# A change to a kernel

A Trainium2 kernel in Tile for eight cores. Each change is traced through the code before it is run; then its result is given, and at the end why.

## The inputs

From the reference program:

~~~python
kernel_name = 'mk_vit_tower_d1_tok_img1024_r4_b172aa'
~~~

The reference program's inputs, by name, type and shape, before any split over the cores:

~~~text
x: bfloat16 [8, 256, 256, 1]
L0_tok_Wa: bfloat16 [1024, 1]
L0_tok_ba: bfloat16 [1]
L0_tok_Wd1: bfloat16 [3072, 3]
L0_tok_bd1: bfloat16 [3]
L0_tok_Wd2: bfloat16 [12288, 3]
L0_tok_bd2: bfloat16 [3]
L0_tok_Wd3: bfloat16 [49152, 3]
L0_tok_bd3: bfloat16 [3]
L0_attn_A: bfloat16 [64]
L0_attn_Wb: bfloat16 [256, 64]
L0_attn_bb: bfloat16 [64]
L0_attn_Wc: bfloat16 [64, 256]
L0_attn_bc: bfloat16 [256]
L0_attn_Wd: bfloat16 [256, 256]
L0_attn_bd: bfloat16 [256]
L0_attn_Wdelta: bfloat16 [256, 64]
L0_attn_bdelta: bfloat16 [64]
L0_ffn_clip_x: bfloat16 [1]
L0_ffn_clip_down: bfloat16 [1]
L0_ffn_w_gate: bfloat16 [704, 256]
L0_ffn_w_up: bfloat16 [704, 256]
L0_ffn_w_down: bfloat16 [256, 704]
~~~

## The kernel

This version passes the check below. Lines that stand in the diff are not repeated here, as marked.

~~~python
import ml_dtypes
import numpy as np
import concourse.bass as bass
from concourse import mybir
from concourse.replica_groups import get_cc_xor_peer_info
BF = mybir.dt.bfloat16
F32 = mybir.dt.float32
I8 = mybir.dt.int8
F16 = mybir.dt.float16
F32R = mybir.dt.float32r
ALU = mybir.AluOpType
# ... lines 12 to 17 stand in the diff
        "x": (ALLC, None, None, None),
        "L0_ffn_w_gate": (ALLC, None),
        "L0_ffn_w_up": (ALLC, None),
        "L0_ffn_w_down": (ALLC, None),
    }
def _consts():
    S = np.zeros((256, 128), np.float32)
    sc = np.zeros((256,), np.float32)
    low = np.zeros((256,), np.float32)
    for base, lvl, high in ((0, 1, 0), (64, 1, 1), (128, 2, 0), (160, 2, 1), (192, 3, 0), (224, 3, 1)):
        w = 1 << lvl
        for i in range(128 // w):
            S[base + i, i * w:(i + 1) * w] = 1.0
            if high:
                S[base + i, i * w + w // 2:(i + 1) * w] = -1.0
            sc[base + i] = 2.0 ** -lvl
            low[base + i] = 1 - high
    c1 = (S * sc[:, None]).T
    salh = np.zeros((128, 2, 256), np.float32)
    sb = np.zeros((128, 2, 128), np.float32)
    for l in range(2):
        s = S[l * 128:(l + 1) * 128]
        lo = low[l * 128:(l + 1) * 128][:, None]
        salh[:, l, :128] = s * lo
        salh[:, l, 128:] = s * (1 - lo)
        sb[:, l] = s
    mask = np.zeros((128, 208), np.float32)
    sel = np.zeros((128, 4, 9), np.float32)
    for p in range(128):
        q = p % 32
        mask[p, q * 3:q * 3 + 3] = 2
        if p < 64 or q < 16:
            mask[p, 96 + q * 3:96 + q * 3 + 3] = 4 if p < 64 else 8
        if 64 <= p < 80:
            mask[p, 192 + p - 64] = 8
        blk = p // 32
        if p >= 64:
            sel[p, 0, 1] = 1
        sel[p, 1, 0 if p < 64 else 2] = 1
        if blk in (1, 3):
            sel[p, 2, 4] = 1
        if blk == 2:
            sel[p, 2, 6] = 1
        sel[p, 3, 3 if blk in (0, 2) else 5] = 1
    bsel = np.zeros((128, 128), np.float32)
    bsel[0, :] = 1
    bsel[1, :64] = 1
    bsel[2, 64:] = 1
    c2 = np.concatenate([salh.reshape(128, 512), sb.reshape(128, 256), mask, np.eye(128, dtype=np.float32), sel.reshape(128, 36), bsel], axis=1)
    return c1.astype(ml_dtypes.bfloat16), c2.astype(np.float16)
def kernel(tc, ins, outs):
    nc = tc.nc
    out = outs[0]
    x = ins["x"]
    c1_np, c2_np = _consts()
    def I(n):
        h = ins[n]
        return h[tuple(slice(None) for _ in h.shape)]
    c1_d = nc.inline_tensor(c1_np, name="haar_fwd")
    c2_d = nc.inline_tensor(c2_np, name="haar_inv")
    id_d = nc.inline_tensor(np.eye(128, dtype=np.float32), name="ident_f32")
    V, A, P, T = nc.vector, nc.scalar, nc.gpsimd, nc.tensor
    with tc.sbuf_pool(name="sb", bufs=1) as sb, tc.psum_pool(name="ps", bufs=1) as ps, tc.manual_schedule():
        def st(shape, dt=F32, name=None):
            return sb.tile(shape, dt, name=name)
        def bank(k, dt=F32, shape=(128, 512), name=None):
            return ps.tile(list(shape), dt, tag=f"bank{k}", name=name or f"bank{k}")
        zz = st([128, 256], BF, "zz")
        V.memset(zz[:], 0.0)
        junk = bank(7, name="junk")
        def fill(n):
            for _ in range(n):
                T.matmul(junk[:, 0:256], lhsT=zz[:, 0:128], rhs=zz[:], start=True, stop=True, skip_group_check=True)
# ... lines 91 to 97 stand in the diff
        nhalf = st([128, 1], F32, "nhalf")
        V.memset(nhalf[:], -0.5)
        P.memset(W23[:].bitcast(F32), 0.0)
        V.memset(W1[0:64, :, 0], 0.0)
        V.memset(Wa[:], 0.0)
        W2 = W23[0:64, :].rearrange("p (R h C n j) -> p R h C n j", R=2, h=2, C=2, j=3)
        W3 = W23[64:128, 0:384].rearrange("p (R h C n j) -> p R h C n j", R=2, h=2, C=2, j=3)
        d3 = I("L0_tok_Wd3").rearrange("(b R i C n) j -> b i R (C n j)", b=3, R=2, i=64, C=2)
        d2 = I("L0_tok_Wd2").rearrange("(b R i C n) j -> b i R (C n j)", b=3, R=2, i=32, C=2)
        d1 = I("L0_tok_Wd1").rearrange("(b R i C n) j -> b i R (C n j)", b=3, R=2, i=16, C=2)
        da = I("L0_tok_Wa").rearrange("(R i C n) o -> i R (C n o)", R=2, i=16, C=2)
        def wdst(w, r0, n, hf):
            return w[r0:r0 + n, :, hf].rearrange("p R C n j -> p R (C n j)")
        C2 = st([128, 512 + 256 + 208 + 128 + 36 + 128], F16, "C2")
        SaLH = C2[:, 0:512]
        Sb = C2[:, 512:768].rearrange("p (l n) -> p l n", l=2)
        maskC = C2[:, 768:976]
        identb = C2[:, 976:1104]
        selC = C2[:, 1104:1140].rearrange("p (k e) -> p k e", k=4)
        bsel = C2[:, 1140:1268]
        brow = st([128, 9], BF, "brow")
        V.memset(brow[:], 0.0)
        V.memset(brow[0:1, 8:9], -1e30)
        Wc = st([128, 256], F32R, "Wc")
        V.memset(Wc[64:128, :].bitcast(F32), 0.0)
        Wg = st([88, 2, 256], BF, "Wg")
        Wdn = st([32, 704], BF, "Wdn")
        clip = st([128, 2], BF, "clip")
        hv = st([64, 3], BF, "hv")
        identf = st([128, 128], F32, "identf")
        Wdb = st([128, 2, 128], F32R, "Wdb")
        Wd = st([128, 2, 256], F32R, "Wd")
        nc.sync.dma_start(out=wdst(W1, 64, 64, 0), in_=d3[0])
        nc.sync.dma_start(out=wdst(W1, 0, 64, 1), in_=d3[1])
        nc.sync.dma_start(out=wdst(W1, 64, 64, 1), in_=d3[2])
        nc.sync.dma_start(out=C2[:], in_=c2_d[:, :])
        nc.sync.dma_start(out=Wa[64:80].rearrange("p R C n -> p R (C n)"), in_=da)
        nc.sync.dma_start(out=brow[0:1, 0:3], in_=I("L0_tok_bd3").unsqueeze(0))
        nc.sync.dma_start(out=brow[1:2, 3:6], in_=I("L0_tok_bd2").unsqueeze(0))
        nc.sync.dma_start(out=brow[2:3, 3:6], in_=I("L0_tok_bd1").unsqueeze(0))
        nc.sync.dma_start(out=brow[0:1, 6:7], in_=I("L0_tok_ba").unsqueeze(0))
        nc.sync.dma_start(out=Wg[:, 0, :], in_=I("L0_ffn_w_gate"))
        nc.sync.dma_start(out=Wg[:, 1, :], in_=I("L0_ffn_w_up"))
        nc.sync.dma_start(out=clip[:, 0:1], in_=I("L0_ffn_clip_x").unsqueeze(0).to_broadcast([128, 1]))
        nc.sync.dma_start(out=clip[:, 1:2], in_=I("L0_ffn_clip_down").unsqueeze(0).to_broadcast([128, 1]))
        nc.sync.dma_start(out=hv[:, 2:3], in_=I("L0_attn_A").unsqueeze(1))
        nc.sync.dma_start(out=hv[:, 0:1], in_=I("L0_attn_bdelta").unsqueeze(1))
        nc.sync.dma_start(out=hv[:, 1:2], in_=I("L0_attn_bb").unsqueeze(1))
        nc.sync.dma_start(out=identf[:], in_=id_d[:, :])
        nc.sync.dma_start(out=Wdn[:], in_=I("L0_ffn_w_down"))
        for (w, d, q) in ((W2, d2, 32), (W3, d1, 16)):
            P.dma_start(out=wdst(w, 32, q, 0), in_=d[0])
            P.dma_start(out=wdst(w, 0, q, 1), in_=d[1])
            P.dma_start(out=wdst(w, 32, q, 1), in_=d[2])
        P.dma_start(out=Wdb[:, :, 0:64], in_=I("L0_attn_Wdelta").rearrange("(k p) h -> p k h", p=128))
        P.dma_start(out=Wdb[:, :, 64:128], in_=I("L0_attn_Wb").rearrange("(k p) h -> p k h", p=128))
        P.dma_start(out=Wd[:], in_=I("L0_attn_Wd").rearrange("(k p) d -> p k d", p=128))
# ... lines 155 to 173 stand in the diff
        WDN = st([128, 6, 256], F16, "WDN")
# ... lines 175 to 186 stand in the diff
                yp = bank(2 * C + R, name="yp")
                T.matmul(yp[:, 0:256], lhsT=X[:, R, C * 128:(C + 1) * 128], rhs=ST[:], start=True, stop=True)
                if R == 0:
                    A.copy(Y[:, C, R], yp[:, 0:256])
                else:
                    V.tensor_copy(Y[:, C, R], yp[:, 0:256])
        fill(1)
        Z1 = st([128, 2, 2, 128], F16, "Z1")
# ... lines 195 to 215 stand in the diff
        V.memset(tm[:, 192:208], 0.0)
        tp = bank(6, name="tp")
        for g in range(4):
            gs = slice(32 * g, 32 * g + 32)
            for b in range(4):
                R, C = b // 2, b % 2
                n0 = 32 * (g % 2)
                T.matmul(tp[gs, 0:96], lhsT=Z1[:, R, C, gs], rhs=W1[:, R, g // 2, C, n0:n0 + 32, :].rearrange("p n j -> p (n j)"),
                         start=(b == 0), stop=(b == 3), tile_position=(0, 32 * g), skip_group_check=True)
        for g in range(4):
            gs = slice(32 * g, 32 * g + 32)
            w = 96 if g < 2 else 48
            for b in range(4):
                R, C = b // 2, b % 2
                o = ((R * 2 + g % 2) * 2 + C) * w
                T.matmul(tp[gs, 96:192], lhsT=Z23[:, R, C, gs], rhs=W23[:, o:o + 96],
                         start=(b == 0), stop=(b == 3), tile_position=(0, 32 * g), skip_group_check=True)
        for b in range(4):
            R, C = b // 2, b % 2
            T.matmul(tp[64:96, 192:208], lhsT=Z23[:, R, C, 64:96], rhs=Wa[:, R, C, :],
# ... lines 236 to 283 stand in the diff
        A.activation(ce[:], cpos[:], ACT.Exp, scale=-1.0)
        sm = st([128, 3], F32, "sm")
        V.tensor_reduce(out=sm[:], in_=ex[:], axis=AX.X, op=ALU.add)
        e4 = st([128, 4, 9], F32, "e4")
        V.tensor_tensor(out=e4[:], in0=ex[:].rearrange("p g s -> p (g s)").unsqueeze(1).to_broadcast([128, 4, 9]), in1=selC, op=ALU.mult)
        sr = st([128, 3], F32, "sr")
        V.reciprocal(sr[:], sm[:])
        hvf = st([64, 3], F32, "hvf")
        V.tensor_copy(hvf[:], hv[:])
        w4 = st([128, 4, 9], F32, "w4")
        V.tensor_tensor(out=w4[:].rearrange("p k (g s) -> p k g s", s=3), in0=e4[:].rearrange("p k (g s) -> p k g s", s=3),
                        in1=sr[:].unsqueeze(1).unsqueeze(3).to_broadcast([128, 4, 3, 3]), op=ALU.mult)
        apos = st([64, 1], F32, "apos")
        A.activation(apos[:], hvf[:, 2:3], ACT.Softplus)
        wt = st([128, 4], F32, "wt")
        V.tensor_reduce(out=wt[:], in_=w4[:], axis=AX.X, op=ALU.add)
        WS = []
        for k, l in ((0, 0), (1, 0), (3, 1), (2, 1)):
# ... lines 302 to 413 stand in the diff
            with tc.collective(replica_groups=GROUPS, shared_outs=[ev[:]], sems=1) as cc:
                inc = cc.remote_dma_broadcast_einops(ev[:], g1[:], remote_sem=cc.sems[0], repeat="R p c -> S p (R c)")
                cc.wait_inc(cc.sems[0], inc, acquire=[ev[:]])
            yield
            s = st([128, 1], F32, "s" + tag)
            V.tensor_reduce(out=s[:], in_=ev[:], axis=AX.X, op=ALU.max)
            inv = st([128, 1], F32, "inv" + tag)
            V.reciprocal(inv[:], s[:])
# ... lines 422 to 520 stand in the diff
                rank = arm.logical % 8
                if rank == 0:
                    cc.wait_entry_barrier(synchronizes=[E[0][:], E[1][:]])
                for R in range(2):
                    if rank:
                        peer = get_cc_xor_peer_info(arm.logical, rank)
                        cc.remote_dma(E[R][:, rank, :], ob[:, R], remote_sem=cc.sems[2 * R + rank // 4], pid=peer.peer_pid, routing_id=peer.peer_routing_id, dma_engine_mask=peer.peer_dma_mask)
                    else:
                        for g, ranks in enumerate((range(1, 4), range(4, 8))):
                            total = sum(bin(get_cc_xor_peer_info(arm.logical ^ r, r).peer_dma_mask).count("1") for r in ranks)
# ... lines 531 to 536 stand in the diff
~~~

## The check

Each version is built for the chip and then run in the instruction-level simulator with its race detector on. The run must end, and the outputs must be finite and agree with the reference within bounds. A version can fail by a data race, a semaphore race, a deadlock, NaN or inf, wrong values, a read of memory that it has not written, or a refusal by the build. The simulator fills memory that was never written with NaN and refuses most reads of bytes that still belong to an earlier tile. Tile gives a tile its slot at its first write; tiles of one tag take their slots in the order in which the code first writes them, while other ready work may be reordered; a deadlock over slots is found when the kernel is built.

## Change 1, to the kernel above

~~~diff
--- before.py
+++ after.py
@@ -12,6 +12,7 @@
 ACT = mybir.ActivationFunctionType
 AX = mybir.AxisListType
 ALLC = ("core_a", "core_b", "hbm")
+MAGIC = 1536.0
 GROUPS = [list(range(8))]
 def input_shard_spec():
     return {
@@ -91,7 +92,7 @@
         X = st([128, 2, 256], BF, "X")
         nc.sync.dma_start(out=X[:], in_=x[0, :, :, 0].rearrange("(r p) c -> p r c", p=128))
         ST = st([128, 256], BF, "ST")
-        P.dma_start(out=ST[:], in_=c1_d[:, :])
+        nc.sync.dma_start(out=ST[:], in_=c1_d[:, :])
         W1 = st([128, 2, 2, 2, 64, 3], BF, "W1")
         W23 = st([128, 768], BF, "W23")
         Wa = st([128, 2, 2, 16], BF, "Wa")
@@ -155,19 +156,20 @@
         P.dma_start(out=Wc[0:64, :], in_=I("L0_attn_Wc"))
         P.dma_start(out=Wc[64:65, :], in_=I("L0_attn_bc").unsqueeze(0))
         P.dma_start(out=Wc[65:66, :], in_=I("L0_attn_bd").unsqueeze(0))
-        ones = st([128, 128], F32, "ones")
-        V.memset(ones[:], 1.0)
-        half = st([128, 128], F32, "half")
-        V.memset(half[:], 0.0)
-        V.memset(half[0:64, 0:64], 1.0)
-        V.memset(half[64:128, 64:128], 1.0)
+        ones = st([128, 128], F32R, "ones")
+        V.memset(ones[:].bitcast(F32), 1.0)
+        half = st([128, 128], F32R, "half")
+        V.memset(half[:].bitcast(F32), 0.0)
+        V.memset(half[0:64, 0:64].bitcast(F32), 1.0)
+        V.memset(half[64:128, 64:128].bitcast(F32), 1.0)
         Z23 = st([128, 2, 2, 128], F16, "Z23")
         V.memset(Z23[:].rearrange("p r c n -> p (r c n)").bitcast(F32), 0.0)
+        Z23r = st([128, 2, 2, 128], F32R, "Z23r")
+        V.memset(Z23r[:].bitcast(F32), 0.0)
         STr = st([128, 256], F32R, "STr")
         V.tensor_copy(STr[:], ST[:])
         warm = st([128, 1], F32, "warm")
         A.activation(warm[:], nhalf[:], ACT.Exp)
-        Z23r = st([128, 2, 2, 128], F32R, "Z23r")
         wgT = st([128, 4, 88], F16, "wgT")
         wdT = st([128, 6, 32], F16, "wdT")
         GU = st([128, 4, 768], F16, "GU")
@@ -175,12 +177,21 @@
         cs = st([64, 257], F32, "cs")
         hT = st([128, 256], F32R, "hT")
         capt = st([64, 256], F32, "capt")
+        cm = st([128, 256], F16, "cm")
+        E = [st([128, 8, 256], BF, f"E{R}") for R in range(2)]
+        cf = st([128, 2], F32, "cf")
+        cge = st([128, 2], F32, "cge")
         P.memset(wdT[64:128, 5, :], 0.0)
         P.memset(GU[:, :, 704:768], 0.0)
         P.memset(cs[:, 0:1], 0.0)
+        P.memset(cm[:], -MAGIC)
         P.memset(hT[64:128, :].bitcast(F32), 1.0)
         P.memset(capt[:], 20.0)
-        fill(8)
+        for R in range(2):
+            P.memset(E[R][:].rearrange("p b c -> p (b c)").bitcast(F32), 0.0)
+        P.tensor_copy(cf[:], clip[:])
+        P.tensor_scalar(out=cge[:], in0=cf[:], scalar1=0.0, scalar2=None, op0=ALU.is_ge)
+        fill(9)
         Y = st([128, 2, 2, 256], F32R, "Y")
         for C in range(2):
             for R in range(2):
@@ -195,21 +206,21 @@
         Z1r = st([128, 2, 2, 128], F32R, "Z1r")
         zp1 = bank(4, name="zp1")
         zp2 = bank(5, name="zp2")
-        for C in range(2):
-            for R in range(2):
-                b = R * 2 + C
-                T.matmul(zp1[:, b * 128:(b + 1) * 128], lhsT=Y[:, C, R, 0:128], rhs=STr[:, 0:128], start=True, stop=True)
-                T.matmul(zp2[:, b * 128:(b + 1) * 128], lhsT=Y[:, C, R, 128:256], rhs=STr[:, 128:256], start=True, stop=True)
+        for zp, o in ((zp1, 0), (zp2, 128)):
+            for C in range(2):
+                for R in range(2):
+                    b = R * 2 + C
+                    T.matmul(zp[:, b * 128:(b + 1) * 128], lhsT=Y[:, C, R, o:o + 128], rhs=STr[:, o:o + 128], start=True, stop=True)
+        fill(1)
         SaLHr = st([128, 512], F32R, "SaLHr")
         zp2v = zp2[:].rearrange("p (r c n) -> p (r c) n", r=2, c=2)
         zhv = Z23[:].rearrange("p r c n -> p (r c) n")
         zrv = Z23r[:].rearrange("p r c n -> p (r c) n")
-        V.memset(Z23r[:].bitcast(F32), 0.0)
         A.copy(Z1[:].rearrange("p r c n -> p (r c n)"), zp1[:])
+        V.tensor_copy(SaLHr[:], SaLH)
         V.tensor_copy(zhv[0:64, :, 0:64], zp2v[0:64, :, 0:64])
         V.tensor_copy(zhv[64:128, :, 64:128], zp2v[64:128, :, 64:128])
         A.copy(Z1r[:].rearrange("p r c n -> p (r c n)"), zp1[:])
-        V.tensor_copy(SaLHr[:], SaLH)
         A.copy(zrv[0:64, :, 0:64], zp2v[0:64, :, 0:64])
         A.copy(zrv[64:128, :, 64:128], zp2v[64:128, :, 64:128])
         tm = st([128, 208], F32, "tm")
@@ -236,48 +247,39 @@
                      start=(b == 0), stop=(b == 3), tile_position=(0, 64), skip_group_check=True)
         V.tensor_tensor(out=tm[:, 0:192], in0=tp[:, 0:192], in1=maskC[:, 0:192], op=ALU.mult)
         V.tensor_tensor(out=tm[64:96, 192:208], in0=tp[64:96, 192:208], in1=maskC[64:96, 192:208], op=ALU.mult)
-        rs = st([128, 7], F32, "rs")
+        rs = st([128, 8], F32R, "rs")
         V.tensor_reduce(out=rs[:, 0:6].rearrange("p (l j) -> p l j", l=2), in_=tm[:, 0:192].rearrange("p (l n j) -> p l j n", l=2, j=3), axis=AX.X, op=ALU.add)
         V.tensor_reduce(out=rs[:, 6:7], in_=tm[:, 192:208], axis=AX.X, op=ALU.add)
         U1 = st([128, 4, 256], F32R, "U1")
         U23 = st([128, 4, 256], F32R, "U23")
-        def inverse_rows(l, Z, U):
+        def inverse_rows(l, Z):
+            ups = []
             for h in range(2):
                 up = bank(2 * l + h, name="up")
                 for q in range(2):
                     b = 2 * h + q
                     T.matmul(up[:, q * 256:(q + 1) * 256], lhsT=Z[:, b // 2, b % 2, :], rhs=SaLHr[:, l * 256:(l + 1) * 256], start=True, stop=True)
-                A.copy(U[:, 2 * h:2 * h + 2].rearrange("p b n -> p (b n)"), up[:])
-        inverse_rows(0, Z1r, U1)
-        wmx = st([88, 2], F32, "wmx")
-        V.tensor_reduce(out=wmx[:], in_=Wg[:], axis=AX.X, op=ALU.max, apply_absolute_value=True)
+                ups.append(up)
+            return ups
+        def evict_rows(ups, U):
+            for h in range(2):
+                A.copy(U[:, 2 * h:2 * h + 2].rearrange("p b n -> p (b n)"), ups[h][:])
         lg = bank(6, name="lg")
+        evict_rows(inverse_rows(0, Z1r), U1)
+        fill(1)
         T.matmul(lg[:, 0:9], lhsT=bsel, rhs=brow[:], start=True, stop=False, skip_group_check=True)
         T.matmul(lg[:, 0:3], lhsT=ones[:], rhs=rs[:, 0:3], start=False, stop=False, skip_group_check=True)
         T.matmul(lg[:, 3:7], lhsT=half[:], rhs=rs[:, 3:7], start=False, stop=True, skip_group_check=True)
-        inverse_rows(1, Z23r, U23)
-        fill(4)
-        cf = st([128, 2], F32, "cf")
-        P.tensor_copy(cf[:], clip[:])
-        cge = st([128, 2], F32, "cge")
-        P.tensor_scalar(out=cge[:], in0=cf[:], scalar1=0.0, scalar2=None, op0=ALU.is_ge)
+        ups = inverse_rows(1, Z23r)
+        fill(10)
         lgv = lg[:, 0:9].rearrange("p (g s) -> p g s", s=3)
         mx = st([128, 3], F32, "mx")
         V.tensor_reduce(out=mx[:], in_=lgv, axis=AX.X, op=ALU.max)
-        winv = st([88, 2], F32, "winv")
-        V.reciprocal(winv[:], wmx[:])
         dl = st([128, 3, 3], F32, "dl")
         V.tensor_tensor(out=dl[:], in0=lgv, in1=mx[:].unsqueeze(2).to_broadcast([128, 3, 3]), op=ALU.subtract)
-        winv127 = st([88, 2], F32, "winv127")
-        V.tensor_scalar(out=winv127[:], in0=winv[:], scalar1=127.0, scalar2=None, op0=ALU.mult)
-        wq = st([88, 2, 256], I8, "wq")
-        wdq = st([88, 2, 256], F16, "wdq")
-        for g in range(2):
-            P.tensor_scalar(out=wq[:, g], in0=Wg[:, g], scalar1=winv127[:, g:g + 1], scalar2=None, op0=ALU.mult)
-        for g in range(2):
-            P.tensor_scalar(out=wdq[:, g], in0=wq[:, g], scalar1=wmx[:, g:g + 1], scalar2=None, op0=ALU.mult)
         ex = st([128, 3, 3], F32, "ex")
         A.activation(ex[:], dl[:], ACT.Exp)
+        evict_rows(ups, U23)
         cpos = st([128, 2], F32, "cpos")
         A.activation(cpos[:], cf[:], ACT.Abs)
         ce = st([128, 2], F32, "ce")
@@ -302,112 +304,110 @@
             w = st([128, 128], F32R, f"WS{k}")
             V.tensor_scalar(out=w[:], in0=Sb[:, l, :], scalar1=wt[:, k:k + 1], scalar2=None, op0=ALU.mult)
             WS.append(w)
+        wmx = st([88, 2], F32, "wmx")
+        V.tensor_reduce(out=wmx[:], in_=Wg[:], axis=AX.X, op=ALU.max, apply_absolute_value=True)
+        winv = st([88, 2], F32, "winv")
+        V.reciprocal(winv[:], wmx[:])
+        wq = st([88, 2, 256], I8, "wq")
+        wdq = st([88, 2, 256], F16, "wdq")
+        for g in range(2):
+            P.tensor_scalar(out=wq[:, g], in0=Wg[:, g], scalar1=winv[:, g:g + 1], scalar2=127.0, op0=ALU.mult, op1=ALU.mult)
+        for g in range(2):
+            P.tensor_scalar(out=wdq[:, g], in0=wq[:, g], scalar1=wmx[:, g:g + 1], scalar2=1.0, op0=ALU.mult, op1=ALU.mult)
         H = [bank(2, shape=(128, 256), name="H0"), bank(3, shape=(128, 256), name="H1")]
         for R in range(2):
             for i, (U, o) in enumerate(((U1, 0), (U1, 128), (U23, 128), (U23, 0))):
                 for C in range(2):
                     T.matmul(H[R][:, C * 128:(C + 1) * 128], lhsT=U[:, R * 2 + C, o:o + 128], rhs=WS[i][:], start=(i == 0 and C == 0), stop=False, skip_group_check=True)
+        fill(8)
+        stats = st([128, 2, 6], F32, "stats")
+        xn = st([128, 2, 256], F32, "xn")
+        mv = st([128, 2, 2, 2], F32, "mv")
+        ve = st([128, 2, 2], F32, "ve")
+        rstd = st([128, 2, 2], F32, "rstd")
+        def moments(n, R):
+            V.bn_stats(stats[:, R], H[R][:])
+            V.bn_aggr(mv[:, n, R], stats[:, R])
+            V.tensor_scalar(out=ve[:, n, R:R + 1], in0=mv[:, n, R, 1:2], scalar1=1e-5, scalar2=None, op0=ALU.add)
+            P.tensor_tensor(out=rstd[:, n, R:R + 1], in0=ve[:, n, R:R + 1], in1=nhalf[:], op=ALU.pow)
+        def norm(R):
+            V.tensor_scalar(out=xn[:, R, :], in0=H[R][:], scalar1=mv[:, 0, R, 0:1], scalar2=rstd[:, 0, R:R + 1], op0=ALU.subtract, op1=ALU.mult)
+        moments(0, 0)
+        moments(0, 1)
+        norm(0)
+        norm(1)
+        identS = st([128, 2, 128], F32, "identS")
+        xnT = st([128, 2, 256], F32R, "xnT")
+        zd, zB = bank(0, shape=(64, 256), name="zd"), bank(1, shape=(64, 256), name="zB")
+        xps = []
+        for R in range(2):
+            xp = bank((4, 6)[R], name="xp")
+            for k in range(2):
+                T.transpose(xp[:, k * 128:(k + 1) * 128], xn[:, R, k * 128:(k + 1) * 128], identf[:])
+            if R == 0:
+                fill(2)
+            xps.append(xp)
         wtp = bank(5, F16, (128, 1024), name="wtp")
         for g in range(2):
             for k in range(2):
                 T.transpose(wtp[:, (g * 2 + k) * 88:(g * 2 + k + 1) * 88], wdq[:, g, k * 128:(k + 1) * 128], identb[0:88, 0:88])
-        fill(6)
-        def layernorm(dst, tag, between=lambda step: None):
-            mv = st([128, 2, 2], F32, "mv" + tag)
-            rstd = st([128, 2], F32, "rstd" + tag)
-            ve = st([128, 2], F32, "ve" + tag)
-            bs = stats
-            def norm(R):
-                V.tensor_scalar(out=dst[:, R, :], in0=H[R][:], scalar1=mv[:, R, 0:1], scalar2=rstd[:, R:R + 1], op0=ALU.subtract, op1=ALU.mult)
-            V.bn_stats(bs[:, 0], H[0][:])
-            between(0)
-            V.bn_aggr(mv[:, 0, :], bs[:, 0])
-            between(1)
-            V.tensor_scalar(out=ve[:, 0:1], in0=mv[:, 0, 1:2], scalar1=1e-5, scalar2=None, op0=ALU.add)
-            P.tensor_tensor(out=rstd[:, 0:1], in0=ve[:, 0:1], in1=nhalf[:], op=ALU.pow)
-            between(2)
-            V.bn_aggr(mv[:, 1, :], bs[:, 1])
-            between(3)
-            V.tensor_scalar(out=ve[:, 1:2], in0=mv[:, 1, 1:2], scalar1=1e-5, scalar2=None, op0=ALU.add)
-            P.tensor_tensor(out=rstd[:, 1:2], in0=ve[:, 1:2], in1=nhalf[:], op=ALU.pow)
-            norm(0)
-            between(4)
-            norm(1)
-        stats = st([128, 2, 6], F32, "stats")
-        xn = st([128, 2, 256], F32, "xn")
+        for R in range(2):
+            A.copy(xnT[:, :, R * 128:(R + 1) * 128], xps[R][:, 0:256].rearrange("p (k t) -> p k t", k=2))
         cd = st([128, 2], F32, "cd")
+        V.tensor_scalar(out=cd[:], in0=ce[:], scalar1=1.0, scalar2=None, op0=ALU.add)
+        cn = st([128, 2], F32, "cn")
+        V.tensor_tensor(out=cn[:], in0=ce[:], in1=cge[:], op=ALU.max)
         crec = st([128, 2], F32, "crec")
-        cn = st([128, 2], F32, "cn")
+        V.reciprocal(crec[:], cd[:])
+        cap = st([64, 1], F32, "cap")
+        V.reciprocal(cap[:], apos[:])
+        anegs = st([64, 1], F32, "anegs")
+        V.tensor_scalar(out=anegs[:], in0=apos[:], scalar1=-1.0, scalar2=None, op0=ALU.mult)
         sig = st([128, 2], F32, "sig")
-        def between(step):
-            if step == 0:
-                V.tensor_scalar(out=cd[:], in0=ce[:], scalar1=1.0, scalar2=None, op0=ALU.add)
-            if step == 1:
-                V.tensor_tensor(out=cn[:], in0=ce[:], in1=cge[:], op=ALU.max)
-            if step == 2:
-                V.bn_stats(stats[:, 1], H[1][:])
-                V.reciprocal(crec[:], cd[:])
-            if step == 3:
-                V.scalar_tensor_tensor(out=sig[:], in0=cn[:], scalar=1.0 / 127.0, in1=crec[:], op0=ALU.mult, op1=ALU.mult)
-            if step == 4:
-                V.tensor_copy(wgT[:].rearrange("p a i -> p (a i)"), wtp[:, 0:352])
-        layernorm(xn, "a", between)
-        identS = st([128, 2, 128], F32, "identS")
-        xnT = st([128, 2, 256], F32R, "xnT")
-        for R in range(2):
-            xp = bank((4, 6)[R], name="xp")
-            for k in range(2):
-                T.transpose(xp[:, k * 128:(k + 1) * 128], xn[:, R, k * 128:(k + 1) * 128], identf[:])
-            A.copy(xnT[:, :, R * 128:(R + 1) * 128], xp[:, 0:256].rearrange("p (k t) -> p k t", k=2))
+        V.scalar_tensor_tensor(out=sig[:], in0=cn[:], scalar=1.0 / 127.0, in1=crec[:], op0=ALU.mult, op1=ALU.mult)
+        V.tensor_scalar(out=capt[:], in0=capt[:], scalar1=cap[:], scalar2=None, op0=ALU.mult)
+        V.tensor_copy(wgT[:].rearrange("p a i -> p (a i)"), wtp[:, 0:352])
         with tc.collective(replica_groups=GROUPS, shared_outs=[GU[:]], sems=1) as cc:
             i1 = cc.remote_dma_broadcast_einops(GU[:, :, 0:704], wgT[:], remote_sem=cc.sems[0], repeat="R p a i -> S p a (R i)")
             cc.wait_inc(cc.sems[0], i1, acquire=[GU[:]])
-        for j in range(2):
-            P.tensor_scalar(out=identS[:, j], in0=identf[:], scalar1=sig[:, j:j + 1], scalar2=None, op0=ALU.mult)
-        anegs = st([64, 1], F32, "anegs")
-        V.tensor_scalar(out=anegs[:], in0=apos[:], scalar1=-1.0, scalar2=None, op0=ALU.mult)
-        cap = st([64, 1], F32, "cap")
-        V.reciprocal(cap[:], apos[:])
-        V.tensor_scalar(out=capt[:], in0=capt[:], scalar1=cap[:], scalar2=None, op0=ALU.mult)
         dmx = st([32, 1], F32, "dmx")
         V.tensor_reduce(out=dmx[:], in_=Wdn[:], axis=AX.X, op=ALU.max, apply_absolute_value=True)
         dinv = st([32, 1], F32, "dinv")
         V.reciprocal(dinv[:], dmx[:])
-        dinv127 = st([32, 1], F32, "dinv127")
-        V.tensor_scalar(out=dinv127[:], in0=dinv[:], scalar1=127.0, scalar2=None, op0=ALU.mult)
-        zd, zB = bank(0, shape=(64, 256), name="zd"), bank(1, shape=(64, 256), name="zB")
-        for h, z in enumerate((zd, zB)):
+        for j in range(2):
+            P.tensor_scalar(out=identS[:, j], in0=identf[:], scalar1=sig[:, j:j + 1], scalar2=1.0, op0=ALU.mult, op1=ALU.mult)
+        dq = st([32, 704], I8, "dq")
+        ddq = st([32, 704], F16, "ddq")
+        P.tensor_scalar(out=dq[:], in0=Wdn[:], scalar1=dinv[:], scalar2=127.0, op0=ALU.mult, op1=ALU.mult)
+        P.tensor_scalar(out=ddq[:], in0=dq[:], scalar1=dmx[:], scalar2=1.0, op0=ALU.mult, op1=ALU.mult)
+        dt_ = st([64, 256], F32, "delta")
+        for R in range(2):
+            rs_ = slice(R * 128, (R + 1) * 128)
             for k in range(2):
-                T.matmul(z[:], lhsT=Wdb[:, k, h * 64:(h + 1) * 64], rhs=xnT[:, k, :], start=(k == 0), stop=(k == 1))
+                T.matmul(zd[:, rs_], lhsT=Wdb[:, k, 0:64], rhs=xnT[:, k, rs_], start=(k == 0 and R == 0), stop=(k == 1), skip_group_check=True)
+            A.activation(dt_[:, rs_], zd[:, rs_], ACT.Softplus, bias=hvf[:, 0:1])
+        for k in range(2):
+            T.matmul(zB[:], lhsT=Wdb[:, k, 64:128], rhs=xnT[:, k, :], start=(k == 0), stop=(k == 1))
         for R in range(2):
             for k in range(2):
                 T.matmul(H[R][:], lhsT=xnT[:, k, R * 128:(R + 1) * 128], rhs=Wd[:, k, :], start=False, stop=False, skip_group_check=True)
-        fill(6)
-        dt_ = st([64, 256], F32, "delta")
-        A.activation(dt_[:], zd[:], ACT.Softplus, bias=hvf[:, 0:1])
-        A.activation(warm[0:64, :], dt_[:, 0:1], ACT.Exp)
+        fill(10)
         V.tensor_tensor_scan(out=cs[:, 1:257], data0=dt_[:], data1=capt[:], initial=0.0, op0=ALU.add, op1=ALU.min)
         df = st([64, 256], F32, "df")
         V.tensor_tensor(out=df[:], in0=cs[:, 1:257], in1=cs[:, 0:256], op=ALU.subtract)
         rr = st([64, 256], F32, "rr")
-        A.activation(rr[:], df[:], ACT.Exp, scale=anegs[:])
         bbar = st([64, 256], F32, "bbar")
         V.scalar_tensor_tensor(out=bbar[:], in0=zB[:], scalar=hvf[:, 1:2], in1=dt_[:], op0=ALU.add, op1=ALU.mult)
-        V.tensor_tensor_scan(out=hT[0:64, :], data0=bbar[:], data1=rr[:], initial=0.0, op0=ALU.add, op1=ALU.mult)
-        for R in range(2):
-            T.matmul(H[R][:], lhsT=hT[:, R * 128:(R + 1) * 128], rhs=Wc[:], start=False, stop=True, skip_group_check=True)
-        dq = st([32, 704], I8, "dq")
-        ddq = st([32, 704], F16, "ddq")
-        A.activation(dq[:], Wdn[:], ACT.Copy, scale=dinv127[:])
-        A.activation(ddq[:], dq[:], ACT.Copy, scale=dmx[:])
-        E = [st([128, 8, 256], BF, f"E{R}") for R in range(2)]
-        for R in range(2):
-            P.memset(E[R][:].rearrange("p b c -> p (b c)").bitcast(F32), 0.0)
-        def global_scale(pm, j, tag, bk, nfill, nfill2):
+        for R in range(2):
+            rs_ = slice(R * 128, (R + 1) * 128)
+            A.activation(rr[:, rs_], df[:, rs_], ACT.Exp, scale=anegs[:])
+            V.tensor_tensor_scan(out=hT[0:64, rs_], data0=bbar[:, rs_], data1=rr[:, rs_], initial=(hT[0:64, 127:128].bitcast(F32) if R else 0.0), op0=ALU.add, op1=ALU.mult)
+            T.matmul(H[R][:], lhsT=hT[:, rs_], rhs=Wc[:], start=False, stop=True, skip_group_check=True)
+            fill(2)
+        def global_scale(pm, j, tag, nfill):
+            tpm = bank(4, name="tpm" + tag)
+            T.matmul(tpm[:, 0:128], lhsT=pm[:].to_broadcast([128, 128]), rhs=identS[:, j], start=True, stop=True)
             fill(nfill)
-            tpm = bank(bk, name="tpm" + tag)
-            T.matmul(tpm[:, 0:128], lhsT=pm[:].to_broadcast([128, 128]), rhs=identS[:, j], start=True, stop=True)
-            fill(nfill2)
             g1 = st([128, 1], F32, "g1" + tag)
             V.tensor_reduce(out=g1[:], in_=tpm[:, 0:128], axis=AX.X, op=ALU.max)
             ev = st([128, 8], F32, "ev" + tag)
@@ -422,99 +422,110 @@
             s127 = st([128, 1], F32, "s127" + tag)
             V.tensor_scalar(out=s127[:], in0=s[:], scalar1=1.0 / 127.0, scalar2=None, op0=ALU.mult)
             yield s127, inv
-        fill(8)
-        xm = st([128, 2, 256], F32, "xm")
-        pm2 = st([128, 2], F32, "pm2")
-        def between2(step):
-            if step == 0:
-                V.bn_stats(stats[:, 1], H[1][:])
-            if step == 4:
-                V.tensor_reduce(out=pm2[:, 0:1], in_=xm[:, 0], axis=AX.X, op=ALU.max, apply_absolute_value=True)
-        layernorm(xm, "b", between2)
+        xc = st([128, 2, 256], F32, "xc")
+        am = st([128, 2], F32, "am")
+        for R in range(2):
+            moments(1, R)
+            A.activation(xc[:, R], H[R][:], ACT.Identity, scale=-1.0, bias=mv[:, 1, R, 0:1])
+        dg = st([128, 2, 128], F32, "dg")
+        for R in range(2):
+            P.tensor_scalar(out=dg[:, R], in0=identf[:], scalar1=rstd[:, 1, R:R + 1], scalar2=-1.0, op0=ALU.mult, op1=ALU.mult)
+        amr = st([128, 1], F32, "amr")
+        pmx = st([128, 1], F32, "pmx")
+        V.tensor_reduce(out=am[:, 0:1], in_=xc[:, 0], axis=AX.X, op=ALU.max, apply_absolute_value=True)
+        V.tensor_reduce(out=am[:, 1:2], in_=xc[:, 1], axis=AX.X, op=ALU.max, apply_absolute_value=True)
+        V.tensor_tensor(out=amr[:], in0=am[:, 0:1], in1=rstd[:, 1, 0:1], op=ALU.mult)
+        V.scalar_tensor_tensor(out=pmx[:], in0=am[:, 1:2], scalar=rstd[:, 1, 1:2], in1=amr[:], op0=ALU.mult, op1=ALU.max)
         h2 = st([128, 2, 256], F32, "h2")
         for R in range(2):
             A.copy(h2[:, R], H[R][:])
         A.activation(warm[:], h2[:, 0, 0:1], ACT.Silu)
-        xt = [bank(5, name="xt0"), bank(6, name="xt1")]
-        V.tensor_reduce(out=pm2[:, 1:2], in_=xm[:, 1], axis=AX.X, op=ALU.max, apply_absolute_value=True)
-        for R in range(2):
-            for k in range(2):
-                T.transpose(xt[k][:, R * 128:(R + 1) * 128], xm[:, R, k * 128:(k + 1) * 128], identf[:])
-        pmx = st([128, 1], F32, "pmx")
-        V.tensor_reduce(out=pmx[:], in_=pm2[:], axis=AX.X, op=ALU.max)
-        gx = global_scale(pmx, 0, "x", 4, 1, 2)
-        next(gx)
-        xts = st([128, 2, 256], F32, "xts")
-        for k in range(2):
-            A.copy(xts[:, k], xt[k][:, 0:256])
         wtd = bank(0, F16, (128, 1024), name="wtd")
         for k in range(6):
             n = 128 if k < 5 else 64
             T.transpose(wtd[0:n, k * 32:(k + 1) * 32], ddq[:, k * 128:k * 128 + n], identb[0:32, 0:32])
-        fill(10)
+        fill(4)
+        gx = global_scale(pmx, 0, "x", 0)
+        next(gx)
+        xt = [bank(5, name="xt0"), bank(6, name="xt1")]
+        for k in range(2):
+            for R in range(2):
+                T.matmul(xt[k][:, R * 128:(R + 1) * 128], lhsT=xc[:, R, k * 128:(k + 1) * 128], rhs=dg[:, R], start=(R == 0), stop=(R == 1), skip_group_check=True)
+        xts = st([128, 2, 256], F32, "xts")
+        for k in range(2):
+            A.copy(xts[:, k], xt[k][:, 0:256])
         V.tensor_copy(wdT[:, 0:5, :].rearrange("p k d -> p (k d)"), wtd[:, 0:160])
         V.tensor_copy(wdT[0:64, 5, :], wtd[0:64, 160:192])
+        gp, up_ = [], []
+        chunks = ((0, 1), (1, 1), (2, 2), (4, 2))
+        for c, (k0, nk) in enumerate(chunks):
+            if nk == 1:
+                bb = bank(c, name=f"gu{c}")
+                gp.append(bb[:, 0:256])
+                up_.append(bb[:, 256:512])
+            else:
+                gp.append(bank((2, 5)[c - 2], name=f"g{c}")[:])
+                up_.append(bank((3, 6)[c - 2], name=f"u{c}")[:])
+        def gateup(c, rhs, first):
+            k0, nk = chunks[c]
+            for dst, a in ((gp[c], 0), (up_[c], 1)):
+                for t in range(nk):
+                    for k in range(2):
+                        T.matmul(dst[:, t * 256:(t + 1) * 256], lhsT=GU[:, a * 2 + k, (k0 + t) * 128:(k0 + t + 1) * 128], rhs=rhs(k),
+                                 start=(first and k == 0 and t == 0 and (nk == 2 or a == 0)), stop=(not first and k == 1), skip_group_check=True)
+        for c in range(4):
+            gateup(c, lambda k: cm[:], True)
         sx, ix = next(gx)
         with tc.collective(replica_groups=GROUPS, shared_outs=[WDN[:]], sems=1) as cc:
             i2 = cc.remote_dma_broadcast_einops(WDN[:], wdT[:], remote_sem=cc.sems[0], repeat="R p k d -> S p k (R d)")
             cc.wait_inc(cc.sems[0], i2, acquire=[WDN[:]])
-        xq8 = [st([128, 256], I8, f"xq8{k}") for k in range(2)]
+        xr = st([128, 2, 256], F16, "xr")
         xq = st([128, 2, 256], F16, "xq")
-        V.tensor_scalar(out=xq8[0][:], in0=xts[:, 0], scalar1=ix[:], scalar2=None, op0=ALU.mult)
-        A.activation(xq8[1][:], xts[:, 1], ACT.Copy, scale=ix[:])
-        V.tensor_copy(xq[:, 0], xq8[0][:])
-        A.copy(xq[:, 1], xq8[1][:])
+        def clamp(dst, src):
+            V.tensor_scalar(out=dst, in0=src, scalar1=MAGIC + 127.0, scalar2=MAGIC - 128.0, op0=ALU.min, op1=ALU.max)
+        V.tensor_scalar(out=xr[:, 0], in0=xts[:, 0], scalar1=ix[:], scalar2=MAGIC, op0=ALU.mult, op1=ALU.add)
+        A.activation(xr[:, 1], xts[:, 1], ACT.Copy, scale=ix[:], bias=MAGIC)
+        clamp(xq[:, 0], xr[:, 0])
+        clamp(xq[:, 1], xr[:, 1])
         hh = st([128, 6, 256], F32, "hh")
-        hm = st([128, 4], F32, "hm")
-        chunks = ((0, 1, 0, 0), (1, 2, 1, 4), (3, 2, 5, 6), (5, 1, 2, 2))
-        def absmax(c):
-            k0, nk = chunks[c][:2]
-            V.tensor_reduce(out=hm[:, c:c + 1], in_=hh[:, k0:k0 + nk, :].rearrange("p t n -> p (t n)"), axis=AX.X, op=ALU.max, apply_absolute_value=True)
-        for c, (k0, nk, bg, bu) in enumerate(chunks):
-            if bg == bu:
-                bb = bank(bg, name=f"gu{c}")
-                gp, upp = bb[:, 0:256], bb[:, 256:512]
-            else:
-                gp, upp = bank(bg, name=f"g{c}")[:], bank(bu, name=f"u{c}")[:]
-            for dst, a in ((gp, 0), (upp, 1)):
-                for t in range(nk):
-                    for k in range(2):
-                        kt = k0 + t
-                        T.matmul(dst[:, t * 256:(t + 1) * 256], lhsT=GU[:, a * 2 + k, kt * 128:(kt + 1) * 128], rhs=xq[:, k, :], start=(k == 0 and t == 0 and (a == 0 or bg != bu)), stop=(k == 1), skip_group_check=True)
+        hm = st([128, 3], F32, "hm")
+        def absmax(j):
+            V.tensor_reduce(out=hm[:, j:j + 1], in_=hh[:, 2 * j:2 * j + 2, :].rearrange("p t n -> p (t n)"), axis=AX.X, op=ALU.max, apply_absolute_value=True)
+        for c, (k0, nk) in enumerate(chunks):
+            gateup(c, lambda k: xq[:, k, :], False)
             sg = st([128, nk * 256], F32, f"sg{c}")
-            A.activation(sg[:], gp, ACT.Silu, scale=sx[:])
-            if c == 3:
-                absmax(1)
-            V.scalar_tensor_tensor(out=hh[:, k0:k0 + nk, :].rearrange("p t n -> p (t n)"), in0=upp, scalar=sx[:], in1=sg[:], op0=ALU.mult, op1=ALU.mult)
-            if c == 0:
-                absmax(0)
-        absmax(2)
-        absmax(3)
+            A.activation(sg[:], gp[c], ACT.Silu, scale=sx[:])
+            V.scalar_tensor_tensor(out=hh[:, k0:k0 + nk, :].rearrange("p t n -> p (t n)"), in0=up_[c], scalar=sx[:], in1=sg[:], op0=ALU.mult, op1=ALU.mult)
+            if c:
+                absmax(c - 1)
         pmh = st([128, 1], F32, "pmh")
         V.tensor_reduce(out=pmh[:], in_=hm[:], axis=AX.X, op=ALU.max)
-        gh = global_scale(pmh, 1, "h", 5, 10, 12)
+        fo = [bank(R, shape=(128, 256), name=f"fo{R}") for R in range(2)]
+        for R in range(2):
+            for kt in range(6):
+                T.matmul(fo[R][:], lhsT=cm[:, 0:128], rhs=WDN[:, kt, :], start=(kt == 0), stop=False, skip_group_check=True)
+        fill(4)
+        gh = global_scale(pmh, 1, "h", 12)
         next(gh)
         sh, ih = next(gh)
-        hq8 = st([128, 6, 256], I8, "hq8")
-        hqb = st([128, 6, 256], F16, "hqb")
-        fo = [bank(R, shape=(128, 256), name=f"fo{R}") for R in range(2)]
-        for a in (0, 2):
-            for kt in (a, a + 1):
-                V.tensor_scalar(out=hq8[:, kt], in0=hh[:, kt], scalar1=ih[:], scalar2=None, op0=ALU.mult)
-            for kt in (a, a + 1):
-                V.tensor_copy(hqb[:, kt], hq8[:, kt])
-        A.activation(hq8[:, 4:6], hh[:, 4:6], ACT.Copy, scale=ih[:])
-        A.copy(hqb[:, 4:6], hq8[:, 4:6])
+        hr = st([128, 6, 256], F16, "hr")
+        hq = st([128, 6, 256], F16, "hq")
+        for R, lo, eng in ((0, 0, V), (0, 3, A), (1, 3, P), (1, 0, V)):
+            r_ = slice(R * 128, (R + 1) * 128)
+            o, i_ = hr[:, lo:lo + 3, r_], hh[:, lo:lo + 3, r_]
+            if eng is A:
+                A.activation(o, i_, ACT.Copy, scale=ih[:], bias=MAGIC)
+            else:
+                eng.tensor_scalar(out=o, in0=i_, scalar1=ih[:], scalar2=MAGIC, op0=ALU.mult, op1=ALU.add)
+            if (R, lo) == (0, 0):
+                clamp(hq[:, 0:3, r_], o)
+            if (R, lo) == (1, 0):
+                clamp(hq[:, 3:6, 0:128], hr[:, 3:6, 0:128])
+                clamp(hq[:, :, r_], hr[:, :, r_])
         ob = st([128, 2, 256], BF, "ob")
-        def down(kt, R, first=False, last=False):
-            T.matmul(fo[R][:], lhsT=hqb[:, kt, R * 128:(R + 1) * 128], rhs=WDN[:, kt, :], start=first, stop=last)
-        for kt in (0, 1, 4, 5):
-            for R in range(2):
-                down(kt, R, first=kt == 0)
-        for R in range(2):
-            down(2, R)
-            down(3, R, last=True)
-        for R in range(2):
+        for R in range(2):
+            for kt in range(6):
+                T.matmul(fo[R][:], lhsT=hq[:, kt, R * 128:(R + 1) * 128], rhs=WDN[:, kt, :], start=False, stop=(kt == 5), skip_group_check=True)
             V.scalar_tensor_tensor(out=ob[:, R], in0=fo[R][:], scalar=sh[:], in1=h2[:, R], op0=ALU.mult, op1=ALU.add)
         with tc.collective(replica_groups=GROUPS, shared_outs=[E[0][:], E[1][:]], sems=4) as cc:
             for arm in tc.SwitchCoreId([mybir.EngineType.Pool], n=128):
@@ -531,6 +542,5 @@
                             cc.wait_inc(cc.sems[2 * R + g], total, acquire=[E[R][:, ranks[0]:ranks[-1] + 1, :]])
         for R in range(2):
             nc.sync.dma_start(out=out[0, R * 128:(R + 1) * 128], in_=ob[:, R])
-        for lo, hi in ((1, 4), (4, 8)):
-            for R in range(2):
+            for lo, hi in ((1, 4), (4, 8)):
                 nc.sync.dma_start(out=out[lo:hi, R * 128:(R + 1) * 128].rearrange("b p c -> p b c"), in_=E[R][:, lo:hi, :])
~~~

### Trace

**Step 1. The hunks in order.**
- `MAGIC = 1536.0` is added.
- The `ST` load moves from the Pool queue to the sync queue.
- `ones` and `half` become F32R, with fills through `bitcast(F32)`. The `Z23r` tile and its memset move earlier.
- New or moved early tiles are `cm` (F16, -1536), `E`, `cf` and `cge`. The fill becomes 9.
- `zp1` is now finished before `zp2` starts (banks 4 and 5), and the `SaLHr` copy moves.
- `rs` goes from F32 width 7 to F32R width 8. `inverse_rows` splits into matmuls and `evict_rows` (banks 0 to 3), and `lg` stays in bank 6.
- Gate/up quantisation moves later and uses two-op `tensor_scalar`.
- Layernorm becomes `moments`/`norm`. `xp` uses banks 4 and 6, and `wtp` uses bank 5.
- `zd` is produced by halves of R, and the scan into `hT` is split in two.
- `xm` gives way to `xc` and `dg`, with `xt` in banks 5 and 6 made by matmul.
- Gate/up and down matmuls are pre-seeded with `cm`. Int8 rounding becomes F16 magic rounding.
- The output DMA loop is nested under one `R` loop.

**Step 2. Early fills.** Does anything read the early tiles before they are written? `cf` is `P.tensor_copy(cf[:], clip[:])`, and `clip` is filled by two sync DMAs issued before it. `cge` reads `cf` on the same partitions, with Tile's dependency on it. `Z23r` is zeroed in full, and `zrv` then overwrites two blocks; no later memset remains to erase them. `E` is zeroed before the final entry barrier that names `E[0]` and `E[1]`. All of these reads have writers.

**Step 3. `zp` order.** Each block b writes 128 columns with `start=True`. Clearing the bank's bits does not clear data, and no block accumulates. The readers `A.copy` and `V.tensor_copy` come after all four blocks of their bank, so the values match the old ones.

**Step 4. Router matmuls.** `lg[:, 0:9]` starts with bsel times brow, then `ones` by `rs[:, 0:3]` and `half` by `rs[:, 3:7]` add onto set bits. Both operands are now F32R, so the types agree. Column 7 of `rs` is never written; is it read? The slices end at 7, so no. Two legality questions remain. `V.tensor_reduce(out=rs[:, 0:6]...` adds into an F32R output, and the first F32R matmul has only 3 moving columns. F32R is four bytes wide, and `hT` is already an F32R output of a scan. The Trainium skill does not say whether an odd column count is allowed for this dtype, nor how the builder classes an F32R sum. This stays open as a risk.

**Step 5. Bank tenancy.** Could a bank's next tile be written by work that sits ahead of its predecessor's last reader?
- Bank 0: yp, up, `zd` (read by Softplus), `wtd` (read by the two `wdT` copies), gu0, fo0.
- Bank 1: yp, up, `zB` (read by `bbar`), gu1, fo1.
- Banks 2 and 3: yp; up of level 1, evicted after `ex`; H, read last by `A.copy(h2...)`; g2 and u2.
- Bank 4: zp1, xp0, tpmx, tpmh.
- Bank 5: zp2, wtp (read by the `wgT` copy), xt0 (read into `xts`), g3.
- Bank 6: tp, lg (read last by `dl`), xp1, xt1, u3.

In every row the last reader is written in the code before the next first write. `evict_rows(ups, U23)` precedes the H matmuls that need both U23 and banks 2 and 3. No cycle forms.

**Step 6. `zd` by halves.** R=0, k=0 has `start=True` and clears the bits of bank 0. R=0, k=1 adds on columns 0:128. R=1, k=0 has `start=False` on columns 128:256, whose bits are clear, so it overwrites; k=1 adds. That follows the Trainium skill's PSUM page: without the first-matmul flag, a clear bit means overwrite. Softplus of half 0 reads the same bank that PE then writes, and Tile serialises same-bank access of two engines.

**Step 7. Split scan.** For R=1, `initial=hT[0:64, 127:128].bitcast(F32)` is the last column of the R=0 scan. The state is carried as `(bbar + h) * rr`, so h at 127 is the right carry. Only F32R rounding of one value is lost. The output columns 128:256 do not overlap the initial operand. A `[64,1]` scalar read just after its write needs a wait on this engine; Tile tracks the tile's bytes and supplies it. `hT[64:128]` remains 1.0 for the bias rows.

**Step 8. Second normalisation.** `xc = -H + mean`, and `dg = identf * rstd * -1`. Then xc transposed times dg gives `(H - mean) * rstd`, transposed. The sign is right. In `xt[k]`, R=0 starts and R=1 overwrites clear columns. `pmx` is `max(am1*rstd1, am0*rstd0)`, equal to the old maximum. `h2` is copied before g2 and u2 take the H banks.

**Step 9. Gate/up seeding.** For c=0, the gate at k=0 starts; the up half has a=1 and nk=1, so no start, and it overwrites clear bits. For c=2, nk=2, dst is a full bank: t=0, k=0 starts, t=1 overwrites columns 256:512, and both k add. Chunk 3 covers tiles 4 and 5, up to column 768, where 704:768 are zero. The second pass has no start, so it adds `W*(q+1536)` to `W*(-1536)`, leaving `W*q`. `cm[:]` supplies the 256 moving columns. The chunks sum to 1+1+2+2 = 6, and `absmax(c-1)` for c=1, 2, 3 covers hh 0:2, 2:4 and 4:6 after they are written.

**Step 10. Magic rounding.** F16 has spacing 1 in [1024, 2048), so `x*ix + 1536` stored as F16 is a rounded integer. The clamps 1663 and 1408 are exactly representable. Cancellation in fp32 costs a small part of the result, far below quantisation error. `A.activation(..., Copy, scale=ix[:], bias=MAGIC)` uses an immediate bias, which the ScalarE page allows.

**Step 11. Down projection.** fo[R] is seeded by six matmuls with `start=(kt == 0)`, after chunks 0 and 1 have been read from banks 0 and 1. WDN is acquired before that. The slices of `hr` are R0 0:3 (V), R0 3:6 (A), R1 3:6 (Pool) and R1 0:3 (V). All four exist before the last clamp over `hr[:, :, r_]`. Rows 64:128 of kt=5 have `wdT` zero, so 1536 times zero adds nothing. Pool touches only SBUF here, as it does for `dg`, `dq`, `ddq` and `identS`.

**Step 12. Collectives and output.** The order is GU, ev x, WDN, ev h, final exchange, the same on every core and the same as before. The output loop still writes rows 1:4 and 4:8 for each R once.

**Step 13. Weighing.** Values, banks and waits close. The riskiest new access is the F32R `rs` path, a sum written as F32R and a three-column F32R matmul. Its bytes are covered by the two reduces, but no printed line closes its legality. If anything breaks, a build refusal would be met first. The forecast leans to a pass.

Verdict before the run: it passes the check (chance of passing: 60 in 100).

### Result

The version was refused by the build.

~~~text
ValueError: Not accumulating in float32! This might be a precision bug. Fix or silence `with nc.allow_low_precision(reason=...):`
~~~

## Trying a fix

Step 4 named this risk: the message refuses an add reduction whose output is not float32, and both reduces into `rs` now write F32R. `sm` and `wt` are F32. This repair sums into F32, then converts for the F32R matmuls, as `STr` does; `ones` and `half` stay F32R.

~~~diff
--- before.py
+++ after.py
@@ -248,7 +248,9 @@
         V.tensor_tensor(out=tm[:, 0:192], in0=tp[:, 0:192], in1=maskC[:, 0:192], op=ALU.mult)
         V.tensor_tensor(out=tm[64:96, 192:208], in0=tp[64:96, 192:208], in1=maskC[64:96, 192:208], op=ALU.mult)
-        rs = st([128, 8], F32R, "rs")
+        rs = st([128, 8], F32, "rs")
         V.tensor_reduce(out=rs[:, 0:6].rearrange("p (l j) -> p l j", l=2), in_=tm[:, 0:192].rearrange("p (l n j) -> p l j n", l=2, j=3), axis=AX.X, op=ALU.add)
         V.tensor_reduce(out=rs[:, 6:7], in_=tm[:, 192:208], axis=AX.X, op=ALU.add)
+        rsr = st([128, 8], F32R, "rsr")
+        V.tensor_copy(rsr[:, 0:7], rs[:, 0:7])
         U1 = st([128, 4, 256], F32R, "U1")
         U23 = st([128, 4, 256], F32R, "U23")
@@ -269,6 +271,6 @@
         fill(1)
         T.matmul(lg[:, 0:9], lhsT=bsel, rhs=brow[:], start=True, stop=False, skip_group_check=True)
-        T.matmul(lg[:, 0:3], lhsT=ones[:], rhs=rs[:, 0:3], start=False, stop=False, skip_group_check=True)
-        T.matmul(lg[:, 3:7], lhsT=half[:], rhs=rs[:, 3:7], start=False, stop=True, skip_group_check=True)
+        T.matmul(lg[:, 0:3], lhsT=ones[:], rhs=rsr[:, 0:3], start=False, stop=False, skip_group_check=True)
+        T.matmul(lg[:, 3:7], lhsT=half[:], rhs=rsr[:, 3:7], start=False, stop=True, skip_group_check=True)
         ups = inverse_rows(1, Z23r)
         fill(10)
~~~

Both sums now end in F32, and the copy writes columns 0:7 of an F32R tile before either matmul reads them. The new tile takes only 32 bytes per partition. The refusal came before the two F32R router matmuls were built, so a rule on their three moving columns or on the odd output start could still show. Another hidden fault in this large change is possible too, so the chance is moderate. Chance of passing: 57 in 100.

The patched version was refused by the build.

~~~text
(Matmult: I-299)Source Kernel "test_kernel:timed_kernel"File "kernel.py",line 273 [INTERNAL_ERROR] [NCC_IXCG864] ISA check failed - Please open a support ticket at https:/issues/new. You may also be able to obtain more information using the 'XLA_IR_DEBUG' and 'XLA_HLO_DEBUG' environment variables.
~~~

### A second try, on top of the first

The sum refusal is gone; another fault that it hid now shows. The message names Matmult I-299, line 273, and a failed ISA check, without the rule. Counted from the hunk that starts at after-line 247, with two lines added by the first try, line 273 is the `ones` matmul. It is F32R with the three moving columns `rsr[:, 0:3]`; the other printed F32R matmuls stream 128 or 256. The change made this operand F32R. The likely rule is an even column count, perhaps an even output start. The `half` matmul has four columns but starts at the odd column 3. This repair supplies even counts and starts: both products now cover `lg[:, 0:8]`, with zeros where a product must add nothing. Padding keeps F32R.

~~~diff
--- before.py
+++ after.py
@@ -251,6 +251,8 @@
         V.tensor_reduce(out=rs[:, 0:6].rearrange("p (l j) -> p l j", l=2), in_=tm[:, 0:192].rearrange("p (l n j) -> p l j n", l=2, j=3), axis=AX.X, op=ALU.add)
         V.tensor_reduce(out=rs[:, 6:7], in_=tm[:, 192:208], axis=AX.X, op=ALU.add)
-        rsr = st([128, 8], F32R, "rsr")
-        V.tensor_copy(rsr[:, 0:7], rs[:, 0:7])
+        rsr = st([128, 2, 8], F32R, "rsr")
+        V.memset(rsr[:].bitcast(F32), 0.0)
+        V.tensor_copy(rsr[:, 0, 0:3], rs[:, 0:3])
+        V.tensor_copy(rsr[:, 1, 3:7], rs[:, 3:7])
         U1 = st([128, 4, 256], F32R, "U1")
         U23 = st([128, 4, 256], F32R, "U23")
@@ -271,6 +273,6 @@
         fill(1)
         T.matmul(lg[:, 0:9], lhsT=bsel, rhs=brow[:], start=True, stop=False, skip_group_check=True)
-        T.matmul(lg[:, 0:3], lhsT=ones[:], rhs=rsr[:, 0:3], start=False, stop=False, skip_group_check=True)
-        T.matmul(lg[:, 3:7], lhsT=half[:], rhs=rsr[:, 3:7], start=False, stop=True, skip_group_check=True)
+        T.matmul(lg[:, 0:8], lhsT=ones[:], rhs=rsr[:, 0, :], start=False, stop=False, skip_group_check=True)
+        T.matmul(lg[:, 0:8], lhsT=half[:], rhs=rsr[:, 1, :], start=False, stop=True, skip_group_check=True)
         ups = inverse_rows(1, Z23r)
         fill(10)
~~~

Eight columns from column 0 meet both an even count and an even start. The `bsel` matmul has already set the bits of `lg[:, 0:9]`, so both products add; the zeroed columns change nothing, and the -1e30 in column 8 is untouched. All 16 columns of `rsr` are written before use. What remains is that the ISA rule is inferred, and that later parts of the change have not yet run. The weight leans to a pass. Chance of passing: 72 in 100.

The patched version passed the check.

The run confirms that the F32 sums and both eight-column F32R products are accepted; the patched version was not run on a chip. The patch cures the fault for the check. It gives up direct writes into `rs` as F32R and adds a memset, two copies and padding. Returning `ones`, `half` and `rs` to F32 would be another repair; it was not run here. The second try says that "the other printed F32R matmuls stream 128 or 256"; this leaves out the `half` matmul, which is printed, is F32R and streamed four. The `ones` matmul that the message names had its output start at column 0 in both tries, so an odd output start does not explain its refusal.

## Why change 1 failed

The rule that decides the first refusal is that an adding reduce must name float32 as its output unless it stands under `nc.allow_low_precision(reason=...)`, as the message offers, and F32R does not count as float32. It is read from the message together with the first patch, after which the build went past it. Which of the two reduces raised it is not printed; likely the first, since it is built first. The Trainium skill's page "VectorE: DVE Perf Modes" gives the engine FP32 internal compute. Before the change the F32 dtype of `rs` protected both sums.

The second refusal names a matmul and a failed ISA check, but no rule. The runs show only that the `ones` matmul reading `rsr[:, 0:3]` was refused and that the pair with eight columns from column 0 passed. That an odd column count was at fault remains an inference, not a settled rule. The F32 operands of the kernel before the change built with the same narrow slices.

On a chip. The build refuses this version, so no program exists and nothing reaches a chip.

The trace in hindsight. Step 4 quoted the first reduce, saw that it "adds into an F32R output", and left the question open, together with the three moving columns. Step 13 named this path the riskiest place and a build refusal as the first failure, yet leaned to a pass. The comparison with `hT` leaned on the wrong kind of instruction: that is a scan's output, which the passing kernel already built, and it shows nothing about an adding `tensor_reduce`. The printed code settles more. The other adding reduces, into `sm` and `wt`, write F32, and so did `rs` before the change; the reduces with `ALU.max` add nothing. The other doubt of step 4 is not settled by the runs: the `ones` matmul with three moving columns was refused and the patched version passed with eight, its output starting at column 0 both times, but the message names no rule.

To carry over. When a change retypes a tile from F32 to another type, such as F32R for a matmul, find every `tensor_reduce` with `op=ALU.add` that writes the tile. Check that the sum ends in an F32 tile, with a copy to the other type after it, or that the lower precision is allowed on purpose with `nc.allow_low_precision`. Then check each narrow F32R matmul apart: a first refusal by the build can hide a second.
